# A change to a kernel

A Trainium2 kernel in Tile. Each change is traced through the code before it is run; then its result is given, and at the end why.

## The inputs

From the reference program:

~~~python
kernel_name = 'mk_seq_postln_d1_jaxref_r4_dfec09'
_drawn_inputs = setup_inputs
def setup_inputs(seed: int=0):
    np.random.seed(seed)
    _w = jnp.asarray
    def _L0_attn_setup():
        import jax, jax.numpy as jnp
        import numpy as np
        B, T, C = (4, 512, 256)
        NUM_HEADS = 16
        OUT_DIM = 256
        HEAD_DIM = OUT_DIM // NUM_HEADS
        key = jax.random.key(seed)
        kx, kk, kq, kv, kp = jax.random.split(key, 5)
        return {'x': jax.random.normal(kx, (B, T, C), dtype=jnp.float32), 'W_key': jax.random.normal(kk, (OUT_DIM, C), dtype=jnp.float32), 'W_query': jax.random.normal(kq, (OUT_DIM, C), dtype=jnp.float32), 'W_value': jax.random.normal(kv, (OUT_DIM, C), dtype=jnp.float32), 'W_proj': jax.random.normal(kp, (OUT_DIM, OUT_DIM), dtype=jnp.float32)}
    _L0_attn_in = _L0_attn_setup()
    def _L0_ffn_setup():
        import jax, jax.numpy as jnp
        import numpy as np
        DIM = 256
        NUM_EXPERTS = 8
        HIDDEN = 1024
        CAP_FACTOR = 2.0
        B, S = (4, 512)
        key = jax.random.key(seed)
        ks = jax.random.split(key, 6)
        scale_r = 1.0 / np.sqrt(DIM)
        scale_1 = 1.0 / np.sqrt(DIM)
        scale_2 = 1.0 / np.sqrt(HIDDEN)
        return {'x': jax.random.normal(ks[0], (B, S, DIM), dtype=jnp.float32), 'router_w': jax.random.uniform(ks[1], (NUM_EXPERTS, DIM), jnp.float32, -scale_r, scale_r), 'w1': jax.random.uniform(ks[2], (NUM_EXPERTS, DIM, HIDDEN), jnp.float32, -scale_1, scale_1), 'b1': jax.random.uniform(ks[3], (NUM_EXPERTS, HIDDEN), jnp.float32, -scale_1, scale_1), 'w2': jax.random.uniform(ks[4], (NUM_EXPERTS, HIDDEN, DIM), jnp.float32, -scale_2, scale_2), 'b2': jax.random.uniform(ks[5], (NUM_EXPERTS, DIM), jnp.float32, -scale_2, scale_2)}
    _L0_ffn_in = _L0_ffn_setup()
    _d = {'L0_attn_x': _L0_attn_in['x'], 'L0_attn_W_key': _L0_attn_in['W_key'], 'L0_attn_W_query': _L0_attn_in['W_query'], 'L0_attn_W_value': _L0_attn_in['W_value'], 'L0_attn_W_proj': _L0_attn_in['W_proj'], 'L0_ffn_router_w': _L0_ffn_in['router_w'], 'L0_ffn_w1': _L0_ffn_in['w1'], 'L0_ffn_b1': _L0_ffn_in['b1'], 'L0_ffn_w2': _L0_ffn_in['w2'], 'L0_ffn_b2': _L0_ffn_in['b2']}
    _x0 = _d['L0_attn_x']
    _d['L0_attn_x'] = jax.random.normal(jax.random.fold_in(jax.random.key(seed), 1), (8, 512, 256), dtype=_x0.dtype)
    del _x0
    return _d
def setup_inputs(seed=0):
    import zlib
    import numpy as np
    out = dict(_drawn_inputs(seed))
    spreads = {}
    factors = {'L0_ffn_b1': 8.0, 'L0_ffn_b2': 8.0}
    for name, (base, spread) in spreads.items():
        noise = np.random.default_rng([zlib.crc32(name.encode()), seed]).standard_normal(out[name].shape)
        drawn = base * np.exp(spread * noise) if base else spread * noise
        out[name] = jnp.asarray(drawn.astype(out[name].dtype))
    for name, factor in factors.items():
        out[name] = (out[name] * factor).astype(out[name].dtype)
    return out
~~~

## The kernel

This version passes the check below.

~~~python
from contextlib import ExitStack
import concourse.bass as bass
import concourse.tile as tile
from concourse import mybir
from concourse.masks import make_identity
from concourse._compat import with_exitstack
F32 = mybir.dt.float32
F32R = mybir.dt.float32r
BF16 = mybir.dt.bfloat16
U32 = mybir.dt.uint32
I32 = mybir.dt.int32
AF = mybir.ActivationFunctionType
ALU = mybir.AluOpType
AX = mybir.AxisListType
PSUM = bass.MemoryType.PSUM
DRAM = bass.MemoryType.DRAM
B, T, C = 8, 512, 256
H, HD = 16, 16
E, HID = 8, 1024
CAP = 129
HB = B // 2
HCAP = HB * CAP
NA, NB = 4 * 128, 5 * 104
EPS = 1e-5
NEG = -1.0e30
@with_exitstack
def attn_moe_kernel(ctx: ExitStack, tc: tile.TileContext, x, xT, wqT, wkT, wvT, wpT, rwT, w1, b1t, w2, b2, out):
    nc = tc.nc
    f = lambda ap: ap.bitcast(F32)
    def mm(*a, **k):
        return tc.keep_in_program_order(nc.tensor.matmul(*a, **k))
    def tp(*a, **k):
        return tc.keep_in_program_order(nc.tensor.transpose(*a, **k))
    keep = tc.keep_in_program_order
    def after(i, j):
        d = mybir.DependencyInfo(mybir.DependencyClass.NoSync, mybir.DependencyReason.DATA)
        tc.add_manual_dep(i.ins, j.ins.name, d, reason="after")
    const = ctx.enter_context(tc.tile_pool(name="const", bufs=1))
    dram = ctx.enter_context(tc.tile_pool(name="dram", bufs=1, space=DRAM))
    ident = const.tile([128, 128], F32, name="ident")
    make_identity(nc, ident)
    mask = const.tile([128, T], F32, name="mask")
    nc.gpsimd.memset(mask, 0.0)
    nc.gpsimd.affine_select(
        out=mask[:, T - 128 :],
        in_=mask[:, T - 128 :],
        pattern=[[-1, 128]],
        compare_op=ALU.is_ge,
        fill=NEG,
        base=0,
        channel_multiplier=1,
    )
    mhalf = const.tile([128, 4], F32, name="mhalf")
    nc.gpsimd.memset(mhalf, -0.5)
    SC = const.tile([128, 4, B * E], F32, name="SC")
    IDX = [const.tile([128, 8 * n], U32, name=f"IDX{n}") for n in (4, 5)]
    GT = [const.tile([128, 8 * n], F32, name=f"GT{n}") for n in (4, 5)]
    b1s = const.tile([128, E * 8], F32, name="b1s")
    x1d = dram.tile([B * T, C], F32, name="x1d")
    accd = dram.tile([B * T, C], F32, name="accd")
    lists = [[dram.tile([E, HCAP], F32, name=f"list{k}{h}") for h in range(2)] for k in range(2)]
    def split(eng_hi, eng_lo, src, hi, lo):
        if eng_hi is nc.scalar:
            nc.scalar.copy(hi, src)
        else:
            eng_hi.tensor_copy(hi, src)
        eng_lo.tensor_tensor(lo, src, f(hi), ALU.subtract)
    dsb = ctx.enter_context(tc.tile_pool(name="dsb", bufs=1))
    mps = ctx.enter_context(tc.tile_pool(name="mps", bufs=2, space=PSUM))
    pools = {}
    def open_pool(nm, **k):
        cm = tc.tile_pool(name=nm, bufs=1, **k)
        pools[nm] = (cm, cm.__enter__())
        return pools[nm][1]
    def close_pool(nm):
        pools.pop(nm)[0].__exit__(None, None, None)
    asb = open_pool("asb")
    ain = open_pool("ain", side="right")
    pp = open_pool("aps", space=PSUM)
    W = {}
    def weight(name, src, tag, pool):
        raw = dsb.tile([128, 2, C], F32, tag=tag, name=f"wraw_{name}")
        nc.sync.dma_start(raw, src.rearrange("(c p) o -> p c o", p=128))
        hi = pool.tile([128, 2, C], F32R, name=f"wh_{name}")
        lo = pool.tile([128, 2, C], F32R, name=f"wl_{name}")
        split(nc.vector, nc.vector, raw, hi, lo)
        W[name] = (hi, lo)
    zero = dsb.tile([128, 32], F32, name="zero")
    nc.vector.memset(zero, 0.0)
    one = dsb.tile([128, 32], F32, name="one")
    nc.vector.memset(one, 1.0)
    rw = dsb.tile([128, 2, 32], F32, name="rw")
    nc.vector.memset(rw, 0.0)
    LEAD = 2.5
    NST = 6
    QS = [asb.tile([128, 2, T], F32R, name=f"qs{i}") for i in range(NST)]
    KS = [asb.tile([128, 2, T], F32R, name=f"ks{i}") for i in range(NST)]
    VA = [asb.tile([128, 4, H, HD, 2], F32, name=f"va{i}") for i in range(2)]
    def clear(i):
        for t in (QS[i], KS[i]):
            nc.gpsimd.memset(t.bitcast(F32), 0.0)
    st, F = {}, {}
    todo = []
    def at(t, u):
        todo.append((t, len(todo), u))
    for i in range(NST):
        at(-75 + i if i < 4 else -40 + 2 * i, lambda i=i: clear(i))
    for i in range(2):
        at((-70, -30)[i], lambda i=i: nc.gpsimd.memset(VA[i], 1.0))
    at(-79, lambda: weight("q", wqT, "oc", ain))
    at(-78, lambda: weight("k", wkT, "rc", ain))
    at(-77, lambda: weight("v", wvT, "r", ain))
    at(-10, lambda: weight("p", wpT, "xn", dsb))
    at(-10, lambda: nc.sync.dma_start(rw[:, :, 0:E], rwT.rearrange("(c p) e -> p c e", p=128)))
    at(-10, lambda: nc.sync.dma_start(b1s, b1t))
    def stage_a(b):
        S = st[b] = {}
        def load():
            xt = ain.tile([128, 2, T], F32, tag="xt", name=f"xt{b}")
            xh = ain.tile([128, 2, T], F32R, tag="xh", name=f"xh{b}")
            xl = ain.tile([128, 2, T], F32R, tag="xl", name=f"xl{b}")
            v = xT[b].rearrange("(c p) t -> p c t", p=128)
            nc.sync.dma_start(xt, v)
            S["x"] = (xt, xh, xl)
        def xsplit(c):
            def go():
                xt, xh, xl = S["x"]
                split(nc.scalar, nc.vector if b == 0 else nc.gpsimd, xt[:, c, :], xh[:, c, :], xl[:, c, :])
            return go
        def qk(nm, oc):
            def go():
                if oc == 0:
                    S[nm] = tuple(ain.tile([128, 2, T], F32R, tag=f"{nm}{s}", name=f"{nm}{s}{b}") for s in "hl")
                _, xh, xl = S["x"]
                wh, wl = W[nm]
                ps = mps.tile([128, T], F32, tag="misc", name=f"ps_{nm}{oc}_{b}")
                n = 0
                for c in range(2):
                    for a_, b_ in ((wh, xh), (wh, xl), (wl, xh)):
                        mm(
                            ps, a_[:, c, oc * 128 : (oc + 1) * 128], b_[:, c, :], start=(n == 0), stop=(n == 5)
                        )
                        n += 1
                hi, lo = S[nm]
                split(nc.scalar, nc.vector, ps, hi[:, oc, :], lo[:, oc, :])
            return go
        def stack(nm, r):
            def go():
                i = (4 * b + r) % NST
                dst = (QS if nm == "q" else KS)[i]
                hi, lo = S[nm]
                for j, s in enumerate((hi, hi, lo) if nm == "q" else (hi, lo, hi)):
                    nc.sync.dma_start(f(dst[j:128:4, :, :]), f(s[32 * r : 32 * r + 32, :, :]))
                if nm == "q" and 4 * b + r >= NST:
                    nc.sync.dma_start(f(dst[3:128:32, :, :]), zero)
                if nm == "k" and 4 * b + r < NST:
                    nc.sync.dma_start(f(dst[3:128:32, :, :]), one)
            return go
        def v(k2):
            def go():
                va = VA[b % 2]
                _, xh, xl = S["x"]
                wh, wl = W["v"]
                ps = mps.tile([128, T], F32, tag="misc", name=f"ps_v{k2}_{b}")
                for kk in range(2):
                    kt = 2 * k2 + kk
                    n = 0
                    for c in range(2):
                        for a_, b_ in ((xh, wh), (xl, wh), (xh, wl)):
                            mm(
                                ps[:, kk * C : (kk + 1) * C],
                                a_[:, c, kt * 128 : (kt + 1) * 128],
                                b_[:, c, :],
                                start=(n == 0),
                                stop=(n == 5),
                            )
                            n += 1
                nc.scalar.copy(
                    va[:, 2 * k2 : 2 * k2 + 2, :, :, 0].rearrange("p k h d -> p k (h d)"),
                    ps.rearrange("p (k c) -> p k c", k=2),
                )
            return go
        t0 = 40 * b
        at(t0 - 100, load)
        at(t0 - 70, xsplit(0))
        at(t0 - 68, xsplit(1))
        for k, (nm, oc) in enumerate((("q", 0), ("q", 1), ("k", 0), ("k", 1))):
            at(t0 - 52 + 3 * k, qk(nm, oc))
        for r in range(4):
            t = t0 + max(-39 + 2 * r, 10 * r - 49)
            at(t, stack("q", r))
            at(t, stack("k", r))
        at(t0 - 34, v(0))
        at(t0 - 32, v(1))
    def stage_b(b, r):
        i = (4 * b + r) % NST
        qs, ks = QS[i], KS[i]
        S = st[b]
        def begin():
            S["mx", r] = asb.tile([128, 2, 2, 4], F32, tag="mx", bufs=2, name=f"mx{b}_{r}")
        def bank(p, segs):
            def go():
                rows = slice(64 * p, 64 * p + 64)
                ps = pp.tile([128, T], F32, tag="s1", bufs=3, name=f"s1_{b}_{r}")
                for n, (oc, qt, o) in enumerate(segs):
                    w = 128 * (qt + 1)
                    mm(
                        ps[:, o : o + w],
                        qs[rows, oc, 128 * qt : 128 * qt + 128],
                        ks[rows, oc, 0:w],
                        start=(n == 0),
                        stop=(n == len(segs) - 1),
                    )
                mx = S["mx", r]
                for oc, qt, o in segs:
                    w = 128 * (qt + 1)
                    jk = asb.tile([128, T], BF16, tag="jk", bufs=2, name=f"jk{b}_{r}")
                    nc.vector.tensor_tensor_reduce(
                        out=jk[:, 0:w],
                        in0=ps[:, o : o + w],
                        in1=mask[:, T - w :],
                        scale=-1.0,
                        scalar=-NEG,
                        op0=ALU.add,
                        op1=ALU.min,
                        accum_out=mx[:, p, oc, qt : qt + 1],
                    )
            return go
        t0 = 10 * (4 * b + r - LEAD) + 0.3
        at(t0, begin)
        for p in range(2):
            u = [bank(p, [(oc, 3, 0)]) for oc in range(2)]
            u += [bank(p, [(oc, 2, 0), (oc, 0, 384)]) for oc in range(2)]
            u.append(bank(p, [(0, 1, 0), (1, 1, 256)]))
            for k, v in enumerate(u):
                at(t0 + 5 * p + k, v)
        def fin():
            mx = S["mx", r].rearrange("p a o q -> p a (o q)")
            nm = asb.tile([128, 2, 2, 8], F32R, tag="nm", bufs=2, name=f"nm{b}_{r}")
            nc.vector.tensor_copy(nm[:, :, 0, :], mx)
            nc.vector.tensor_tensor(nm[:, :, 1, :], mx, f(nm[:, :, 0, :]), ALU.subtract)
            S["nm", r] = nm
        def fin2():
            nm = S["nm", r]
            pt = mps.tile([128, T], F32, tag="misc", name=f"pt{b}_{r}")
            tp(pt[0:32, 0:128], f(nm).rearrange("p a l k -> p (a l k)"), ident)
            nmt = asb.tile([32, 128], F32R, tag="nmt", bufs=2, name=f"nmt{b}_{r}")
            nc.scalar.copy(nmt, pt[0:32, 0:128])
            nc.sync.dma_start(f(qs[3:128:32, :, :]), f(nmt))
        at(t0 + 9.5, fin)
        at(t0 + 14, fin2)
    def stage_c(b, r):
        i = (4 * b + r) % NST
        qs, ks = QS[i], KS[i]
        S = st[b]
        P = {}
        def bank(g, k, p, segs):
            def go():
                rows = slice(64 * p, 64 * p + 64)
                if k == 0:
                    n = 2 if g == 2 else 4
                    P[g] = asb.tile([128, n, T], F32, tag=f"P{g}", bufs=1, name=f"P{b}_{r}_{g}")
                ps = pp.tile([128, T], F32, tag="s2", bufs=2, name=f"s2_{b}_{r}")
                for n, (oc, kt, o) in enumerate(segs):
                    w = T - 128 * kt
                    mm(
                        ps[:, o : o + w],
                        ks[rows, oc, 128 * kt : 128 * kt + 128],
                        qs[rows, oc, 128 * kt : T],
                        start=(n == 0),
                        stop=(n == len(segs) - 1),
                    )
                nc.scalar.activation(P[g][:, k, :], ps, AF.Exp, scale=2.0**-10)
            return go
        def sel(g, step, o):
            def go():
                v = P[g].rearrange("p k (a t) -> p (k a) t", t=step)[:, :, o : o + 128]
                F["sel"] = nc.gpsimd.affine_select(
                    out=v,
                    in_=v,
                    pattern=[[0, v.shape[1]], [1, 128]],
                    compare_op=ALU.is_ge,
                    fill=0.0,
                    base=0,
                    channel_multiplier=-1,
                )
            return go
        def av(kt):
            def go():
                va = VA[b % 2]
                if kt == 0:
                    S["av"] = pp.tile([128, T], F32, tag="av", bufs=1, name=f"av{b}_{r}")
                ps = S["av"]
                w = T - 128 * kt
                g, o = ((0, 0), (1, 0), (2, None), (1, 384))[kt]
                for j in range(4):
                    oc, p = j // 2, j % 2
                    k, o_ = (p, 256 * oc) if kt == 2 else (2 * p + oc, o)
                    mm(
                        ps[32 * j : 32 * j + 32, 128 * kt : T],
                        va[:, kt, 4 * r + j, :, :].rearrange("p d a -> p (d a)"),
                        P[g][:, k, o_ : o_ + w],
                        start=(kt == 0),
                        stop=(kt == 2),
                    )
                if kt == 2:
                    o32 = asb.tile([128, T], F32, tag="o32", bufs=2, name=f"o32_{b}_{r}")
                    nc.scalar.copy(o32, ps)
                    if r == 0:
                        S["oc"] = dsb.tile([128, 2, T], F32, tag="oc", bufs=1, name=f"oc{b}")
                        S["rs"] = dsb.tile([128, 64], F32, tag="rs", bufs=2, name=f"rs{b}")
                    nc.sync.dma_start(S["oc"][64 * (r % 2) : 64 * (r % 2) + 64, r // 2, :], o32[0:128:2, :])
                    nc.sync.dma_start(S["rs"][32 * r : 32 * r + 32, :], o32[1:128:32, :])
            return go
        t0 = 10 * (4 * b + r)
        for p in range(2):
            for oc in range(2):
                k = 2 * p + oc
                at(t0 + k, bank(0, k, p, [(oc, 0, 0)]))
                at(t0 + 4 + k, bank(1, k, p, [(oc, 1, 0), (oc, 3, 384)]))
            at(t0 + 8 + p, bank(2, p, p, [(0, 2, 0), (1, 2, 256)]))
        at(t0 + 3.1, sel(0, 512, 0))
        at(t0 + 7.1, sel(1, 512, 0))
        at(t0 + 7.2, sel(1, 512, 384))
        at(t0 + 9.1, sel(2, 256, 0))
        at(t0 + 6.6, av(0))
        at(t0 + 11.6, av(1))
        at(t0 + 12.1, av(3))
        at(t0 + 14.1, av(2))
    def stage_d(b):
        S = st[b]
        def recip():
            S["xn"] = dsb.tile([128, 4, C], F32, tag="xn", bufs=1, name=f"xn{b}")
            nc.sync.dma_start(S["xn"], x[b].rearrange("(j p) c -> p j c", p=128))
            rr = dsb.tile([128, 64], F32, tag="rr", bufs=2, name=f"rr{b}")
            nc.vector.reciprocal(rr, S["rs"])
            rh = dsb.tile([16, T], F32, tag="rh", bufs=1, name=f"rh{b}")
            nc.sync.dma_start(rh, rr)
            rc = dsb.tile([128, 2, T], F32, tag="rc", bufs=1, name=f"rc{b}")
            for oc in range(2):
                s = rh[8 * oc : 8 * oc + 8, :]
                src = bass.AP(tensor=s.tensor, offset=s.offset, ap=[[s.ap[0][0], 8], [0, 16], [1, T]])
                nc.sync.dma_start(rc[:, oc, :], src)
            S["rc"] = rc
        def norm(oc):
            def go():
                if oc == 0:
                    S["a"] = tuple(
                        dsb.tile([128, 2, T], F32R, tag=f"a{k}", bufs=1, name=f"a{k}{b}") for k in "hl"
                    )
                    S["r"] = dsb.tile([128, 4, C], F32, tag="r", bufs=1, name=f"r{b}")
                a = S["oc"][:, oc, :]
                ah, al = S["a"]
                eng = nc.vector if b == B - 1 else nc.gpsimd
                eng.tensor_tensor(a, a, S["rc"][:, oc, :], ALU.mult)
                split(nc.scalar, eng, a, ah[:, oc, :], al[:, oc, :])
            return go
        def proj(t2):
            def go():
                ah, al = S["a"]
                wh, wl = W["p"]
                ps = mps.tile([128, T], F32, tag="misc", name=f"ps_p{t2}_{b}")
                for tt in range(2):
                    t = 2 * t2 + tt
                    n = 0
                    for c in range(2):
                        for a_, b_ in ((ah, wh), (al, wh), (ah, wl)):
                            mm(
                                ps[:, tt * C : (tt + 1) * C],
                                a_[:, c, t * 128 : (t + 1) * 128],
                                b_[:, c, :],
                                start=(n == 0),
                                stop=(n == 5),
                            )
                            n += 1
                rr = S["r"].rearrange("p j c -> p (j c)")[:, t2 * 512 : t2 * 512 + 512]
                xx = S["xn"].rearrange("p j c -> p (j c)")[:, t2 * 512 : t2 * 512 + 512]
                nc.vector.scalar_tensor_tensor(rr, ps, 2.0**-8, xx, ALU.mult, ALU.add)
            return go
        def stats():
            S["ln"] = ln_stats(dsb, S["r"], f"a{b}")
        def x1j(j):
            def go():
                if j == 0:
                    S["x1"] = dsb.tile([128, 4, C], F32, tag="x1", bufs=1, name=f"x1_{b}")
                ln_apply(nc.vector if b == B - 1 else nc.gpsimd, S["ln"], S["r"], S["x1"], j)
            return go
        def store():
            v = lambda d: d[b * T : (b + 1) * T, :].rearrange("(j p) c -> p j c", p=128)
            nc.sync.dma_start(v(x1d), S["x1"])
            nc.sync.dma_start(v(accd), S["x1"])
        def x1t(c):
            def go():
                if c == 0:
                    S["x1t"] = dsb.tile([128, 2, T], F32, tag="rc", bufs=1, name=f"x1t{b}")
                ps = mps.tile([128, T], F32, tag="misc", name=f"ps_t{c}_{b}")
                for j in range(4):
                    tp(ps[:, 128 * j : 128 * j + 128], S["x1"][:, j, 128 * c : 128 * c + 128], ident)
                nc.scalar.copy(S["x1t"][:, c, :], ps)
            return go
        def router():
            ps = mps.tile([128, T], F32, tag="misc", name=f"ps_r{b}")
            for c in range(2):
                for j in range(4):
                    mm(
                        ps[32 * j : 32 * j + 32, 0:128],
                        rw[:, c, :],
                        S["x1t"][:, c, 128 * j : 128 * j + 128],
                        start=(c == 0),
                        stop=(c == 1),
                    )
            lg = dsb.tile([128, 128], F32, tag="lg", bufs=2, name=f"lg{b}")
            nc.scalar.copy(lg, ps[:, 0:128])
            S["lg"] = lg
        def gates():
            lg = S["lg"]
            pt = mps.tile([128, T], F32, tag="misc", name=f"ps_rt{b}")
            tp(pt[:, 0:128], lg, ident)
            l = pt[:, 0:128].rearrange("p (j e) -> p j e", e=32)[:, :, 0:E]
            m = dsb.tile([128, 4], F32, tag="rm", bufs=2, name=f"rm{b}")
            d = dsb.tile([128, 4, E], F32, tag="rd", bufs=2, name=f"rd{b}")
            s = dsb.tile([128, 4], F32, tag="rsm", bufs=2, name=f"rsm{b}")
            bc = lambda t: t.unsqueeze(2).to_broadcast([128, 4, E])
            nc.vector.tensor_reduce(m, l, AX.X, ALU.max)
            nc.vector.tensor_tensor(d, l, bc(m), ALU.subtract)
            nc.scalar.activation(d, d, AF.Exp)
            nc.vector.tensor_reduce(s, d, AX.X, ALU.add)
            nc.vector.reciprocal(s, s)
            nc.vector.tensor_tensor(SC[:, :, E * b : E * b + E], d, bc(s), ALU.mult)
        t0 = 40 * b + 40
        last = b == B - 1
        at(t0 + 4.5, recip)
        at(t0 + 11, norm(0))
        at(t0 + 13, norm(1))
        at(t0 + (15 if last else 22), proj(0))
        at(t0 + (16 if last else 25), proj(1))
        at(t0 + (16.5 if last else 26), stats)
        for j in range(4):
            at(t0 + (19 if last else 29.6 + j), x1j(j))
        at(t0 + (21 if last else 33), store)
        at(t0 + (24 if last else 36), x1t(0))
        at(t0 + (25 if last else 37), x1t(1))
        at(t0 + (26.5 if last else 39), router)
        at(t0 + (28 if last else 41), gates)
    def ln_stats(pool, r, nm, behind=None):
        stt = pool.tile([128, 4, 6], F32, tag="bst", bufs=2, name=f"bst_{nm}")
        mv = pool.tile([128, 4, 2], F32, tag="bmv", bufs=2, name=f"bmv_{nm}")
        rs = pool.tile([128, 4], F32, tag="brs", bufs=2, name=f"brs_{nm}")
        nmn = pool.tile([128, 4], F32, tag="bnm", bufs=2, name=f"bnm_{nm}")
        for j in range(4):
            i = nc.vector.bn_stats(stt[:, j, :], r[:, j, :])
            if behind is not None:
                after(i, behind)
            nc.vector.bn_aggr(mv[:, j, :], stt[:, j, :])
        nc.vector.tensor_scalar(rs, mv[:, :, 1], EPS, None, ALU.add)
        nc.vector.tensor_scalar(nmn, mv[:, :, 0], -1.0, None, ALU.mult)
        nc.gpsimd.tensor_tensor(rs, rs, mhalf, ALU.pow)
        return nmn, rs
    def ln_apply(eng, ln, r, o, j):
        nmn, rs = ln
        eng.tensor_scalar(o[:, j, :], r[:, j, :], nmn[:, j : j + 1], rs[:, j : j + 1], ALU.add, ALU.mult)
    def top(half, t0, dt, t1):
        R = HB * E
        NR = (CAP + 7) // 8
        K = {}
        def begin():
            ps = mps.tile([128, T], F32, tag="misc", name=f"ps_sc{half}")
            for j in range(4):
                tp(ps[0:R, 128 * j : 128 * j + 128], SC[:, j, R * half : R * half + R], ident)
            K["s"] = dsb.tile([R, T], F32, tag="tk_s", name=f"tk_s{half}")
            nc.scalar.copy(K["s"], ps[0:R, :])
            K["v"] = dsb.tile([R, NR * 8], F32, tag="tk_v", name=f"tk_v{half}")
            K["i"] = dsb.tile([R, NR * 8], U32, tag="tk_i", name=f"tk_i{half}")
            io = dsb.tile([R, 1], I32, tag="tk_io", name=f"tk_io{half}")
            nc.gpsimd.iota(io, pattern=[[0, 1]], base=R * half, channel_multiplier=1)
            nc.vector.tensor_scalar(io, io, 3, 9, ALU.logical_shift_right, ALU.logical_shift_left)
            K["o"] = dsb.tile([R, 1], F32, tag="tk_o", name=f"tk_o{half}")
            nc.vector.tensor_copy(K["o"], io)
        def round_(n):
            def go():
                w = slice(8 * n, 8 * n + 8)
                keep(nc.vector.max(K["v"][:, w], K["s"]))
                keep(nc.vector.max_index(K["i"][:, w], K["v"][:, w], K["s"]))
                if n + 1 < NR:
                    keep(nc.vector.match_replace(K["s"], K["v"][:, w], K["s"], -1.0))
            return go
        def fin():
            fi = dsb.tile([R, NR * 8], F32, tag="tk_f", name=f"tk_f{half}")
            nc.vector.tensor_copy(fi, K["i"])
            nc.vector.tensor_scalar(fi, fi, K["o"], None, ALU.add)
            for k, src in enumerate((fi, K["v"])):
                nc.sync.dma_start(
                    lists[k][half].rearrange("e (b s) -> b e s", b=HB), src[:, 0:CAP]
                )
            K["rl"] = []
            for k in range(2):
                nt, w = (4, 128) if half == 0 else (5, 104)
                rl = dsb.tile([8 * nt, w], F32, tag="tk_rl", bufs=2, name=f"rl{k}{half}")
                la, lb = lists[k]
                if half == 0:
                    for t in range(nt):
                        nc.sync.dma_start(rl[t : 8 * nt : nt, :], la[:, CAP * t : CAP * t + w])
                else:
                    with nc.allow_non_contiguous_dma(reason="the last token of each batch"):
                        nc.sync.dma_start(rl[0 : 8 * nt : nt, 0:HB], la[:, CAP - 1 : HCAP : CAP])
                    nc.sync.dma_start(rl[0 : 8 * nt : nt, HB:w], lb[:, 0 : w - HB])
                    for t in range(1, nt):
                        nc.sync.dma_start(rl[t : 8 * nt : nt, :], lb[:, w * t - HB : w * t - HB + w])
                K["rl"].append(rl)
        def fin2():
            nt, w = (4, 128) if half == 0 else (5, 104)
            for rl, dst in zip(K["rl"], (IDX, GT)):
                pt = mps.tile([128, T], F32, tag="misc", name=f"ps_rl{half}")
                tp(pt[0:w, 0 : 8 * nt], rl, ident[0 : 8 * nt, 0 : 8 * nt])
                nc.vector.tensor_copy(dst[half][0:w, :], pt[0:w, 0 : 8 * nt])
        at(t0, begin)
        for n in range(NR):
            at(t0 + 1 + dt * n, round_(n))
        at(t0 + 1 + dt * NR, fin)
        at(t1, fin2)
    def open_weights():
        close_pool("ain")
        F["w"] = open_pool("fw", side="right")
    def open_experts():
        close_pool("aps")
        close_pool("asb")
        F["sb"] = open_pool("fsb")
        F["ps"] = open_pool("fps", space=PSUM)
    units = [(0, e, 0, 4) for e in range(E - 2)] + [(1, e, 0, 5) for e in range(E)]
    units += [(0, E - 2, 0, 4), (0, E - 1, 2, 4), (0, E - 1, 0, 2)]
    NU = len(units)
    NT, TW = (4, 5), (128, 104)
    def rows(h, t):
        return (t + 1 if h == 0 else B) * T
    def load_w(u, q):
        def go():
            e = units[u][1]
            r1 = F["w"].tile([128, 2, 256], F32, tag="r1", bufs=2, name=f"r1_{u}_{q}")
            r2 = F["w"].tile([128, 2, C], F32, tag="r2", bufs=2, name=f"r2_{u}_{q}")
            nc.sync.dma_start(r1, w1[e, :, 256 * q : 256 * q + 256].rearrange("(c p) h -> p c h", p=128))
            nc.sync.dma_start(r2, w2[e, 256 * q : 256 * q + 256, :].rearrange("(k p) c -> p k c", p=128))
            F["raw", u, q] = (r1, r2)
        return go
    def split_w(u, q):
        def go():
            w = []
            for nm, raw in zip(("w1", "w2"), F["raw", u, q]):
                hi, lo = (F["w"].tile([128, 2, 256], F32R, tag=f"{nm}{k}", bufs=4, name=f"{nm}{k}_{u}_{q}") for k in "hl")
                split(nc.scalar, nc.vector, raw, hi, lo)
                w += [hi, lo]
            F["w", u, q] = w
        return go
    def gather(u):
        h, e, t0, t1 = units[u]
        xg = []
        for t in range(t0, t1):
            g = F["w"].tile([128, C], F32, tag="xg", bufs=10, name=f"xg{u}_{t}")
            c = NT[h] * e + t
            i = nc.gpsimd.indirect_dma_start(
                out=g[: TW[h], :],
                out_offset=None,
                in_=x1d[0 : rows(h, t), :],
                in_offset=bass.IndirectOffsetOnAxis(ap=IDX[h][: TW[h], c : c + 1], axis=0),
            )
            if u:
                after(i, F["sel"])
            xg.append(g)
        F["xg", u] = xg
        b2s = F["w"].tile([128, C], F32, tag="b2s", bufs=2, name=f"b2s_{u}")
        nc.sync.dma_start(b2s, b2[e : e + 1, :].to_broadcast([128, C]))
        F["b2", u] = b2s
    def blocks(u):
        h, _, t0, t1 = units[u]
        n = (t1 - t0) * TW[h]
        k = (n + 511) // 512
        return [(n // k * i, n // k) for i in range(k)]
    def tok(u, c):
        def go():
            h, e, ta, tb = units[u]
            n = tb - ta
            if c == 0:
                F["x", u] = tuple(
                    F["w"].tile([128, 2, NB], F32R, tag=f"xe{k}", bufs=2, name=f"xe{k}{u}") for k in "hl"
                )
            xh, xl = F["x", u]
            w = TW[h]
            for t0, t1 in ((0, min(n, 4)), (4, n)):
                if t0 >= n:
                    continue
                ps = mps.tile([128, T], F32, tag="misc", name=f"tr{u}_{c}")
                for t in range(t0, t1):
                    tp(
                        ps[:, (t - t0) * w : (t - t0 + 1) * w],
                        F["xg", u][t][:w, 128 * c : 128 * c + 128],
                        ident[:w, :w],
                    )
                cs = slice(t0 * w, t1 * w)
                split(nc.scalar, nc.vector, ps[:, 0 : (t1 - t0) * w], xh[:, c, cs], xl[:, c, cs])
        return go
    def up(u, hc):
        def go():
            h, e, t0, t1 = units[u]
            xh, xl = F["x", u]
            w1h, w1l = F["w", u, hc // 2][0:2]
            hs = slice(128 * (hc % 2), 128 * (hc % 2) + 128)
            sb = F["sb"]
            g = sb.tile([128, NB], F32, tag="g", bufs=2, name=f"g{u}_{hc}")
            hh = sb.tile([128, NB], F32R, tag="hh", bufs=4, name=f"hh{u}_{hc}")
            hl = sb.tile([128, NB], F32R, tag="hl", bufs=4, name=f"hl{u}_{hc}")
            for o, w in blocks(u):
                ps = F["ps"].tile([128, T], F32, tag="up", bufs=3, name=f"up{u}_{hc}")
                n = 0
                for c in range(2):
                    for a_, b_ in ((w1h, xh), (w1h, xl), (w1l, xh)):
                        mm(ps[:, 0:w], a_[:, c, hs], b_[:, c, o : o + w], start=(n == 0), stop=(n == 5))
                        n += 1
                for d in (hh, g):
                    nc.scalar.activation(d[:, o : o + w], ps[:, 0:w], AF.Gelu, bias=b1s[:, 8 * e + hc : 8 * e + hc + 1])
            w = (t1 - t0) * TW[h]
            F["hl"] = nc.vector.tensor_tensor(hl[:, 0:w], g[:, 0:w], f(hh[:, 0:w]), ALU.subtract)
            F["h", u, hc] = (hh, hl)
        return go
    def down(u, hc):
        def go():
            h, e, t0, t1 = units[u]
            n = t1 - t0
            hh, hl = F["h", u, hc]
            w2h, w2l = F["w", u, hc // 2][2:4]
            if hc == 0:
                F["acc", u] = [
                    F["ps"].tile([128, 2, C], F32, tag="acc", bufs=3, name=f"acc{u}_{k}") for k in range((n + 1) // 2)
                ]
            w = TW[h]
            for t in range(n):
                acc = F["acc", u][t // 2]
                first = hc == 0 and t % 2 == 0
                last = hc == 7 and (t % 2 == 1 or t + 1 == n)
                for k, (a_, b_) in enumerate(((hh, w2h), (hl, w2h), (hh, w2l))):
                    mm(
                        acc[:w, t % 2, :],
                        a_[:, t * w : (t + 1) * w],
                        b_[:, hc % 2, :],
                        start=(first and k == 0),
                        stop=(last and k == 2),
                    )
        return go
    def combine(u):
        def go():
            h, e, t0, t1 = units[u]
            w = TW[h]
            for t in reversed(range(t0, t1)) if u >= NU - 3 else range(t0, t1):
                c = NT[h] * e + t
                y = F["sb"].tile([128, C], F32, tag="y", bufs=5, name=f"y{u}_{t}")
                acc = F["acc", u][(t - t0) // 2][:w, (t - t0) % 2, :]
                nc.vector.tensor_tensor(y[:w, :], acc, F["b2", u][:w, :], ALU.add)
                if u >= NU - 2:
                    F["y", t] = y
                    continue
                nc.scalar.mul(y[:w, :], y[:w, :], GT[h][:w, c : c + 1])
                nc.gpsimd.indirect_dma_start(
                    out=accd[0 : rows(h, t), :],
                    out_offset=bass.IndirectOffsetOnAxis(ap=IDX[h][:w, c : c + 1], axis=0),
                    in_=y[:w, :],
                    in_offset=None,
                    compute_op=ALU.add,
                )
        return go
    def spread_setup():
        F["io"] = F["sb"].tile([128, T], F32, name="tok_io")
        ii = F["sb"].tile([128, T], I32, name="tok_ii")
        nc.gpsimd.iota(ii, pattern=[[1, T]], base=0, channel_multiplier=0)
        nc.gpsimd.tensor_copy(F["io"], ii)
    def spread_gates(t):
        def go():
            c = 4 * (E - 1) + t
            p = F["sb"].tile([128, 1], F32, tag="pos", bufs=4, name=f"pos{t}")
            nc.vector.tensor_copy(p, IDX[0][:, c : c + 1])
            nc.vector.tensor_scalar(p, p, -float(T * t), None, ALU.add)
            oh = F["sb"].tile([128, T], F32, tag="oh", bufs=4, name=f"oh{t}")
            nc.vector.tensor_scalar(oh, F["io"], p, GT[0][:, c : c + 1], ALU.is_equal, ALU.mult)
            F["oh", t] = oh
        return go
    def last_norm(b):
        S = {}
        def load():
            if b < HB:
                S["r"] = F["sb"].tile([128, 4, C], F32, tag="fr", bufs=4, name=f"fin{b}")
            else:
                S["r"] = dsb.tile([128, 4, C], F32, tag=("oc", "r", "rc", "xn")[b % 4], name=f"fin{b}")
            nc.sync.dma_start(S["r"], accd[b * T : (b + 1) * T, :].rearrange("(j p) c -> p j c", p=128))
        def go():
            r = S["r"]
            if b < HB:
                for k in range(2):
                    ps = F["ps"].tile([128, 2, C], F32, tag="up", bufs=3, name=f"sp{b}_{k}")
                    for j in range(2):
                        jj = 2 * k + j
                        mm(ps[:, j, :], F["oh", b][:, 128 * jj : 128 * jj + 128], F["y", b], start=(j == 0), stop=(j == 1))
                    nc.vector.tensor_tensor(r[:, 2 * k : 2 * k + 2, :], r[:, 2 * k : 2 * k + 2, :], ps, ALU.add)
            o = F["sb"].tile([128, 4, C], F32, tag="fo", bufs=4, name=f"fo{b}")
            ln = ln_stats(dsb, r, f"f{b}", F["hl"])
            nmn, rs = ln
            nmr = dsb.tile([128, 4], F32, tag="fnm", bufs=2, name=f"fnm{b}")
            nc.gpsimd.tensor_tensor(nmr, nmn, rs, ALU.mult)
            for j in range(4):
                if j == 3:
                    ln_apply(nc.gpsimd, ln, r, o, j)
                else:
                    nc.scalar.activation(o[:, j, :], r[:, j, :], AF.Identity, bias=nmr[:, j : j + 1], scale=rs[:, j : j + 1])
            nc.sync.dma_start(out[b].rearrange("(j p) c -> p j c", p=128), o)
        return load, go
    for b in range(B):
        stage_a(b)
        for r in range(4):
            stage_b(b, r)
            stage_c(b, r)
        stage_d(b)
    TA = 40 * B - 10 + 15
    UW = 22
    TF = [TA + 1]
    for _, _, t0, t1 in units:
        TF.append(TF[-1] + UW * min(t1 - t0, 4) / 4)
    top(0, 203, 5.5, TA - 15)
    top(1, 349, 3, TF[5] - 5)
    at(40 * (B - 1) - 31, open_weights)
    at(TA, open_experts)
    for u in range(NU):
        T0 = TF[u]
        n = units[u][3] - units[u][2]
        dt, LAG = (2.7, 2) if n > 2 else (1.35, 3)
        at(TA - 12 if u == 0 else T0 - 14, lambda u=u: gather(u))
        for c in range(2):
            at(TA - 5 + c if u == 0 else T0 - 6 + 1.3 * c, tok(u, c))
        for hc in range(8):
            at(T0 + dt * hc, up(u, hc))
            at(T0 + dt * (hc + LAG) + dt / 2, down(u, hc))
        at(T0 + dt * (7 + LAG + 0.5) + 0.1, combine(u))
        for q in range(4):
            if u and units[u][:2] == units[u - 1][:2]:
                at(T0 - 0.1, lambda u=u, q=q: F.__setitem__(("w", u, q), F["w", u - 1, q]))
            elif u:
                at(T0 + 2 * dt * q - 20, load_w(u, q))
                at(T0 + 2 * dt * q - 12, split_w(u, q))
            else:
                at(TA - 45 + 6 * q, load_w(u, q))
                at(TA - 38 + 6 * q, split_w(u, q))
    T0 = TF[NU - 3]
    at(T0, spread_setup)
    for t in range(HB):
        at(T0 + 2 + 4 * t, spread_gates(t))
    for b in range(B):
        load, go = last_norm(b)
        k = b - HB if b >= HB else HB - 1 - b
        at(T0 + (19.5 + k if b >= HB else (30.5, 33.5, 36.5, 39.5)[k]), load)
        at(T0 + (23 + 3 * k if b >= HB else (37.5, 39.5, 48, 48.1)[k]), go)
    for _, _, u in sorted(todo, key=lambda v: v[:2]):
        u()
    for nm in ("fps", "fsb", "fw"):
        close_pool(nm)
def kernel(**inputs):
    import numpy as np
    import concourse.bacc as bacc
    from concourse.bass_utils import run_bass_kernel_spmd
    a = {k: np.asarray(v) for k, v in inputs.items()}
    ct = np.ascontiguousarray
    x = a["L0_attn_x"]
    def pairs(w):
        return ct(w.reshape(4, 2, 32, C).transpose(1, 0, 2, 3).reshape(C, C).T)
    host = {
        "x": x,
        "xT": x.transpose(0, 2, 1),
        "wqT": pairs(a["L0_attn_W_query"]),
        "wkT": pairs(a["L0_attn_W_key"]),
        "wvT": a["L0_attn_W_value"].T,
        "wpT": a["L0_attn_W_proj"].T,
        "rwT": a["L0_ffn_router_w"].T,
        "w1": a["L0_ffn_w1"],
        "b1t": a["L0_ffn_b1"].reshape(E, 8, 128).transpose(2, 0, 1).reshape(128, E * 8),
        "w2": a["L0_ffn_w2"],
        "b2": a["L0_ffn_b2"],
    }
    nc = bacc.Bacc("TRN2", target_bir_lowering=False, num_devices=1)
    arrays, args = {}, []
    for name, arr in host.items():
        arr = ct(arr)
        arrays[f"in_{name}"] = arr
        args.append(nc.dram_tensor(f"in_{name}", arr.shape, mybir.dt.from_np(arr.dtype), kind="ExternalInput").ap())
    o = nc.dram_tensor("out_0", (B, T, C), F32, kind="ExternalOutput").ap()
    with tile.TileContext(nc, schedule_with_timeline_sim=True) as tc:
        attn_moe_kernel(tc, *args, o)
    r = run_bass_kernel_spmd(nc, [arrays], core_ids=[0])
    return r.results[0]["out_0"]
~~~

## The check

Each version is built for the chip and then run in the instruction-level simulator with its race detector on. The run must end, and the outputs must be finite and agree with the reference within bounds. A version can fail by a data race, a semaphore race, a deadlock, NaN or inf, wrong values, a read of memory that it has not written, or a refusal by the build. The simulator fills memory that was never written with NaN and refuses most reads of bytes that still belong to an earlier tile. Tile gives a tile its slot at its first write; tiles of one tag take their slots in the order in which the code first writes them, while other ready work may be reordered; a deadlock over slots is found when the kernel is built.

## Change 1, to the kernel above

~~~diff
--- before.py
+++ after.py
@@ -20,7 +20,8 @@
 CAP = 129
 HB = B // 2
 HCAP = HB * CAP
-NA, NB = 4 * 128, 5 * 104
+NT = (4, 5)
+NB = 4 * 128 + 2 * HB
 EPS = 1e-5
 NEG = -1.0e30
 @with_exitstack
@@ -233,7 +234,7 @@
             u += [bank(p, [(oc, 2, 0), (oc, 0, 384)]) for oc in range(2)]
             u.append(bank(p, [(0, 1, 0), (1, 1, 256)]))
             for k, v in enumerate(u):
-                at(t0 + 5 * p + k, v)
+                at(t0 + 2 * k + p, v)
         def fin():
             mx = S["mx", r].rearrange("p a o q -> p a (o q)")
             nm = asb.tile([128, 2, 2, 8], F32R, tag="nm", bufs=2, name=f"nm{b}_{r}")
@@ -295,7 +296,7 @@
                 g, o = ((0, 0), (1, 0), (2, None), (1, 384))[kt]
                 for j in range(4):
                     oc, p = j // 2, j % 2
-                    k, o_ = (p, 256 * oc) if kt == 2 else (2 * p + oc, o)
+                    k, o_ = (p, 256 * oc) if kt == 2 else (2 * oc + p, o)
                     mm(
                         ps[32 * j : 32 * j + 32, 128 * kt : T],
                         va[:, kt, 4 * r + j, :, :].rearrange("p d a -> p (d a)"),
@@ -315,7 +316,7 @@
         t0 = 10 * (4 * b + r)
         for p in range(2):
             for oc in range(2):
-                k = 2 * p + oc
+                k = 2 * oc + p
                 at(t0 + k, bank(0, k, p, [(oc, 0, 0)]))
                 at(t0 + 4 + k, bank(1, k, p, [(oc, 1, 0), (oc, 3, 384)]))
             at(t0 + 8 + p, bank(2, p, p, [(0, 2, 0), (1, 2, 256)]))
@@ -493,26 +494,26 @@
                     lists[k][half].rearrange("e (b s) -> b e s", b=HB), src[:, 0:CAP]
                 )
             K["rl"] = []
+            nt = NT[half]
             for k in range(2):
-                nt, w = (4, 128) if half == 0 else (5, 104)
-                rl = dsb.tile([8 * nt, w], F32, tag="tk_rl", bufs=2, name=f"rl{k}{half}")
+                rl = dsb.tile([8 * nt, 128], F32, tag="tk_rl", bufs=2, name=f"rl{k}{half}")
                 la, lb = lists[k]
-                if half == 0:
-                    for t in range(nt):
-                        nc.sync.dma_start(rl[t : 8 * nt : nt, :], la[:, CAP * t : CAP * t + w])
-                else:
+                if half == 1:
+                    nc.vector.memset(rl, 0.0)
+                for t in range(4):
+                    o = CAP * t if half == 0 else 128 * t
+                    nc.sync.dma_start(rl[t : 8 * nt : nt, :], lists[k][half][:, o : o + 128])
+                if half == 1:
                     with nc.allow_non_contiguous_dma(reason="the last token of each batch"):
-                        nc.sync.dma_start(rl[0 : 8 * nt : nt, 0:HB], la[:, CAP - 1 : HCAP : CAP])
-                    nc.sync.dma_start(rl[0 : 8 * nt : nt, HB:w], lb[:, 0 : w - HB])
-                    for t in range(1, nt):
-                        nc.sync.dma_start(rl[t : 8 * nt : nt, :], lb[:, w * t - HB : w * t - HB + w])
+                        nc.sync.dma_start(rl[4 : 8 * nt : nt, 0:HB], la[:, CAP - 1 : HCAP : CAP])
+                    nc.sync.dma_start(rl[4 : 8 * nt : nt, HB : 2 * HB], lb[:, 4 * 128 : HCAP])
                 K["rl"].append(rl)
         def fin2():
-            nt, w = (4, 128) if half == 0 else (5, 104)
+            nt = NT[half]
             for rl, dst in zip(K["rl"], (IDX, GT)):
                 pt = mps.tile([128, T], F32, tag="misc", name=f"ps_rl{half}")
-                tp(pt[0:w, 0 : 8 * nt], rl, ident[0 : 8 * nt, 0 : 8 * nt])
-                nc.vector.tensor_copy(dst[half][0:w, :], pt[0:w, 0 : 8 * nt])
+                tp(pt[:, 0 : 8 * nt], rl, ident[0 : 8 * nt, 0 : 8 * nt])
+                nc.vector.tensor_copy(dst[half], pt[:, 0 : 8 * nt])
         at(t0, begin)
         for n in range(NR):
             at(t0 + 1 + dt * n, round_(n))
@@ -529,14 +530,16 @@
     units = [(0, e, 0, 4) for e in range(E - 2)] + [(1, e, 0, 5) for e in range(E)]
     units += [(0, E - 2, 0, 4), (0, E - 1, 2, 4), (0, E - 1, 0, 2)]
     NU = len(units)
-    NT, TW = (4, 5), (128, 104)
+    def width(h, t):
+        return 2 * HB if h == 1 and t == 4 else 128
     def rows(h, t):
         return (t + 1 if h == 0 else B) * T
     def load_w(u, q):
         def go():
             e = units[u][1]
             r1 = F["w"].tile([128, 2, 256], F32, tag="r1", bufs=2, name=f"r1_{u}_{q}")
-            r2 = F["w"].tile([128, 2, C], F32, tag="r2", bufs=2, name=f"r2_{u}_{q}")
+            pool, n = (F["sb"], 6) if units[u][0] else (F["w"], 2)
+            r2 = pool.tile([128, 2, C], F32, tag="r2", bufs=n, name=f"r2_{u}_{q}")
             nc.sync.dma_start(r1, w1[e, :, 256 * q : 256 * q + 256].rearrange("(c p) h -> p c h", p=128))
             nc.sync.dma_start(r2, w2[e, 256 * q : 256 * q + 256, :].rearrange("(k p) c -> p k c", p=128))
             F["raw", u, q] = (r1, r2)
@@ -557,10 +560,10 @@
             g = F["w"].tile([128, C], F32, tag="xg", bufs=10, name=f"xg{u}_{t}")
             c = NT[h] * e + t
             i = nc.gpsimd.indirect_dma_start(
-                out=g[: TW[h], :],
+                out=g[: width(h, t), :],
                 out_offset=None,
                 in_=x1d[0 : rows(h, t), :],
-                in_offset=bass.IndirectOffsetOnAxis(ap=IDX[h][: TW[h], c : c + 1], axis=0),
+                in_offset=bass.IndirectOffsetOnAxis(ap=IDX[h][: width(h, t), c : c + 1], axis=0),
             )
             if u:
                 after(i, F["sel"])
@@ -571,7 +574,7 @@
         F["b2", u] = b2s
     def blocks(u):
         h, _, t0, t1 = units[u]
-        n = (t1 - t0) * TW[h]
+        n = sum(width(h, t) for t in range(t0, t1))
         k = (n + 511) // 512
         return [(n // k * i, n // k) for i in range(k)]
     def tok(u, c):
@@ -583,19 +586,16 @@
                     F["w"].tile([128, 2, NB], F32R, tag=f"xe{k}", bufs=2, name=f"xe{k}{u}") for k in "hl"
                 )
             xh, xl = F["x", u]
-            w = TW[h]
-            for t0, t1 in ((0, min(n, 4)), (4, n)):
-                if t0 >= n:
-                    continue
-                ps = mps.tile([128, T], F32, tag="misc", name=f"tr{u}_{c}")
-                for t in range(t0, t1):
-                    tp(
-                        ps[:, (t - t0) * w : (t - t0 + 1) * w],
-                        F["xg", u][t][:w, 128 * c : 128 * c + 128],
-                        ident[:w, :w],
-                    )
-                cs = slice(t0 * w, t1 * w)
-                split(nc.scalar, nc.vector, ps[:, 0 : (t1 - t0) * w], xh[:, c, cs], xl[:, c, cs])
+            ps = mps.tile([128, T], F32, tag="misc", name=f"tr{u}_{c}")
+            for t in range(min(n, 4)):
+                tp(ps[:, 128 * t : 128 * t + 128], F["xg", u][t][:, 128 * c : 128 * c + 128], ident)
+            w = 128 * min(n, 4)
+            split(nc.scalar, nc.vector, ps[:, 0:w], xh[:, c, 0:w], xl[:, c, 0:w])
+            if c == 1 and n == 5:
+                ps = mps.tile([128, 2, 8], F32, tag="misc", name=f"tr{u}_8")
+                for k in range(2):
+                    tp(ps[:, k, :], F["xg", u][4][:8, 128 * k : 128 * k + 128], ident[:8, :8])
+                split(nc.scalar, nc.vector, ps, xh[:, :, w:NB], xl[:, :, w:NB])
         return go
     def up(u, hc):
         def go():
@@ -604,7 +604,7 @@
             w1h, w1l = F["w", u, hc // 2][0:2]
             hs = slice(128 * (hc % 2), 128 * (hc % 2) + 128)
             sb = F["sb"]
-            g = sb.tile([128, NB], F32, tag="g", bufs=2, name=f"g{u}_{hc}")
+            g = sb.tile([128, NB], F32, tag="g", bufs=8, name=f"g{u}_{hc}")
             hh = sb.tile([128, NB], F32R, tag="hh", bufs=4, name=f"hh{u}_{hc}")
             hl = sb.tile([128, NB], F32R, tag="hl", bufs=4, name=f"hl{u}_{hc}")
             for o, w in blocks(u):
@@ -616,43 +616,55 @@
                         n += 1
                 for d in (hh, g):
                     nc.scalar.activation(d[:, o : o + w], ps[:, 0:w], AF.Gelu, bias=b1s[:, 8 * e + hc : 8 * e + hc + 1])
-            w = (t1 - t0) * TW[h]
+            w = sum(wd for _, wd in blocks(u))
             F["hl"] = nc.vector.tensor_tensor(hl[:, 0:w], g[:, 0:w], f(hh[:, 0:w]), ALU.subtract)
-            F["h", u, hc] = (hh, hl)
+            F["h", u, hc], F["g", u, hc] = (hh, hl), g
         return go
     def down(u, hc):
         def go():
             h, e, t0, t1 = units[u]
-            n = t1 - t0
+            n = min(t1 - t0, 4)
             hh, hl = F["h", u, hc]
             w2h, w2l = F["w", u, hc // 2][2:4]
             if hc == 0:
                 F["acc", u] = [
-                    F["ps"].tile([128, 2, C], F32, tag="acc", bufs=3, name=f"acc{u}_{k}") for k in range((n + 1) // 2)
+                    F["ps"].tile([128, 2, C], F32, tag="acc", bufs=3, name=f"acc{u}_{k}") for k in range((t1 - t0 + 1) // 2)
                 ]
-            w = TW[h]
+            w = 128
             for t in range(n):
                 acc = F["acc", u][t // 2]
                 first = hc == 0 and t % 2 == 0
                 last = hc == 7 and (t % 2 == 1 or t + 1 == n)
                 for k, (a_, b_) in enumerate(((hh, w2h), (hl, w2h), (hh, w2l))):
                     mm(
-                        acc[:w, t % 2, :],
+                        acc[:, t % 2, :],
                         a_[:, t * w : (t + 1) * w],
                         b_[:, hc % 2, :],
                         start=(first and k == 0),
                         stop=(last and k == 2),
                     )
+            if t1 == 5 and hc % 4 == 3:
+                for q in range(hc - 3, hc + 1):
+                    mm(
+                        F["acc", u][2][32 * (q % 4) : 32 * (q % 4) + 8, 0, :],
+                        F["g", u, q][:, 512:520],
+                        F["raw", u, q // 2][1][:, q % 2, :],
+                        start=(hc == 3),
+                        stop=(hc == 7),
+                    )
         return go
     def combine(u):
         def go():
             h, e, t0, t1 = units[u]
-            w = TW[h]
             for t in reversed(range(t0, t1)) if u >= NU - 3 else range(t0, t1):
                 c = NT[h] * e + t
                 y = F["sb"].tile([128, C], F32, tag="y", bufs=5, name=f"y{u}_{t}")
-                acc = F["acc", u][(t - t0) // 2][:w, (t - t0) % 2, :]
-                nc.vector.tensor_tensor(y[:w, :], acc, F["b2", u][:w, :], ALU.add)
+                acc = F["acc", u][(t - t0) // 2][:, (t - t0) % 2, :]
+                w = width(h, t)
+                nc.vector.tensor_tensor(y[:w, :], acc[:w, :], F["b2", u][:w, :], ALU.add)
+                if w < 128:
+                    for i in range(1, 4):
+                        nc.vector.tensor_tensor(y[:w, :], y[:w, :], acc[32 * i : 32 * i + w, :], ALU.add)
                 if u >= NU - 2:
                     F["y", t] = y
                     continue
@@ -705,6 +717,8 @@
             for j in range(4):
                 if j == 3:
                     ln_apply(nc.gpsimd, ln, r, o, j)
+                elif j == 2 and b < 2:
+                    ln_apply(nc.vector, ln, r, o, j)
                 else:
                     nc.scalar.activation(o[:, j, :], r[:, j, :], AF.Identity, bias=nmr[:, j : j + 1], scale=rs[:, j : j + 1])
             nc.sync.dma_start(out[b].rearrange("(j p) c -> p j c", p=128), o)
~~~

### Trace

1. The hunks in order.
- Constants: `NT` becomes global and `NB = 4 * 128 + 2 * HB` = 520.
- stage_b: the score banks interleave p at `t0 + 2 * k + p`.
- stage_c and av: P's k index becomes `2 * oc + p`.
- top: the `rl` tiles become 128 wide, with a memset, and the half-1 lists become four tiles of 128 plus one of 8. fin2 transposes all 128 columns.
- width(): replaces TW in gather, blocks and combine.
- load_w: r2 of h=1 units moves to `F["sb"]` with 6 buffers.
- tok: the fifth tile goes through a [128,2,8] PSUM tile.
- up: g goes from 2 to 8 buffers and is kept in F.
- down: fp32 matmuls for the last 8 tokens, in four PSUM quadrants. combine adds those quadrants.
- last_norm: j == 2 moves to VectorE for b < 2.

2. stage_b. For p=0, k=0..4 the times are t0, +2, .. +8; for p=1 they are +1 .. +9. `fin` stays at t0+9.5, so all mx columns are written first. Each bank() allocates its own s1 tile, so the two row groups never write one bank together.

3. stage_c. Is P read by the new numbering everywhere? j=1 gives oc=0, p=1, k=1. The bank writer with p=1, oc=0 also has k=1, at t0+1. The k==0 call (p=0, oc=0) still comes first and creates P[g]. Group 2 keeps k=p on both sides. The selects at 3.1, 7.1 and 9.1 follow the last bank of each group. Consistent.

4. top. For half 1, rl is [40,128]. `nc.vector.memset(rl, 0.0)` fills it, then rows t, t+5, .. receive `128 * t` for t=0..3, covering lb[0:512]. Row 4 takes la[128:516:129], four tokens, and lb[512:516], four tokens, so 8 of 8. For half 0, o=129t leaves exactly the token that la's strided read picks up. The transpose [40,128] to [128,40] fills dst[1] completely. The indices of one scatter belong to one expert and distinct tokens, so none repeats.

5. gather and tok. For h=1, t=4, width is 8, and `F["xg", u][4][:8, ...]` reads only gathered rows. For t<4 all 128 rows are gathered. w=512, and `xh[:, :, w:NB]` is 8 columns for both c, matching ps [128,2,8]. For unit 15, n=2 and w=256. blocks gives 520/2 = 260 twice, within a bank. No unwritten column is read.

6. down. At hc=3, q=0..3 write rows 0, 32, 64, 96 (+8) with start=True; at hc=7, q=4..7 add to the same quadrants. The Trainium skill's PSUM page says the clear covers the bank times the quadrants written, so the four starts do not clear each other. All matmuls have K=128, so no two row tiles meet in the bank. w2 chunk hc is raw q//2, row block q%2, which agrees with "(k p) c". Both operands are F32: g and r2. combine reads acc[0:8], [32:40], [64:72], [96:104], all written. Each add has one PSUM input and one SBUF input, so the rule about two SBUF inputs in different quadrants does not apply.

7. Slots. Does keeping r2 until down create a cycle? Take unit u at T0, dt 2.7. load_w(u+1, 2), at T0+12.8, is the seventh r2 tile and needs (u,0), released by down(u,3) at T0+14.85. That down needs only unit u's weights, loaded earlier. No PE work ahead of it needs load_w(u+1,2). load_w(u+2,0), at T0+24, needs (u,2), released by down(u,7) at T0+25.65. Of unit u+1's up and down steps, only up(u+1,0) and up(u+1,1) come before it, and of the weights they need only w(u+1,0). For g, up(u+1,4) at T0+32.8 follows down(u,7). acc[2] is first written at hc=3, still before the next unit's acc. No cycle.

8. `F["sb"]` opens at TA=325. The first h=1 unit loads at 458-20=438, so the key exists.

9. Space. fsb gains 6 × 2048 for r2 and 6 × 2080 for g, 24768 bytes per partition. That is not small, so the phase with const, dsb, fsb and fw open is totalled, with slots padded to 32 bytes.
- const: 512 + 2048 + 32 + 1024 + 288 + 288 + 256 = 4448.
- dsb: zero, one, rw 512; oc, rc, r, xn 16384; wh_p, wl_p 4096; rs, rr 1024; rh 2048; ah, al 8192; x1 4096; lg 1024; rm, rd, rsm 384; bst, bmv, brs, bnm 384; tk_s 2048; tk_v, tk_i, tk_f 1632; tk_io, tk_o 64; tk_rl 1024; fnm 64. Sum 42976.
- fw: r1 4096; r2 4096; four weight tags 32768; xg 10240; b2s 2048; xe pair 16640. Sum 69888.
- fsb: r2 12288; g 16640; hh, hl 16640; y 5120; tok_io, tok_ii 4096; pos 128; oh 8192; fr 16384; fo 16384. Sum 95872.

Total: 4448 + 42976 + 69888 + 95872 = 213184.

10. Limit. The Trainium skill's SBUF page gives 224 KiB active less 16 KiB of descriptor scratch, 212992 bytes. The total exceeds that by 192 bytes. As a cross-check, the earlier peak has asb in place of fsb: QS and KS 49152, VA 16384, mx 128, jk 2048, nm 256, nmt 1024, P 20480, o32 4096, together 93568. That phase totals 210880 and fits. The new fsb is 2304 bytes larger than asb, against a margin of 2112.

11. Is any counted slot avoidable? fr, fo, oh and pos come late, but a pool holds its tags for its whole life, and fsb closes only at the end. r2 in fw stays because h=0 units use it. Without the padding of the small slots (mhalf, rm, rsm, brs, bnm, tk_io, tk_o, fnm, pos: 344 bytes) the total would be 212840 and would fit by 152 bytes. So the padding decides.

12. last_norm. The VectorE ln_apply uses nmn and rs as [P,1] scalars, written by ln_stats, and computes the same formula. It is ordered by tile dependencies.

13. Weighing. Data flow, indices, PSUM groups and slot order all close; the riskiest new access, the quadrant accumulation into acc[2], closes with `start=(hc == 3)`. What remains is the SBUF total, 192 bytes over the limit with padded slots, which would be met at build before anything runs. The margin is so narrow that a pass remains possible. The forecast is a refusal for lack of space.

Verdict before the run: the build refuses it (chance of passing: 45 in 100).

### Result

The version was refused by the build.

~~~text
ValueError: Not enough space for pool "fsb" with 93.625 kb per partition, max_allocated=0 in MemoryType.SB. There was 93.28125 kb per partition left
  Pool allocated at kernel.py:74
  line 804, in kernel: attn_moe_kernel(tc, *args, o)
~~~

## Trying a fix

Steps 9 and 10 found it: "fsb" at 93.625 kb is the counted 95872 bytes. The 93.28125 kb left is 95520, so 352 bytes are missing, not 192. Dropping one of g's 8 buffers returns 2080 bytes and leaves the deferred fp32 matmuls intact.

~~~diff
--- before.py
+++ after.py
@@ -605,5 +605,5 @@
             hs = slice(128 * (hc % 2), 128 * (hc % 2) + 128)
             sb = F["sb"]
-            g = sb.tile([128, NB], F32, tag="g", bufs=8, name=f"g{u}_{hc}")
+            g = sb.tile([128, NB], F32, tag="g", bufs=7, name=f"g{u}_{hc}")
             hh = sb.tile([128, NB], F32R, tag="hh", bufs=4, name=f"hh{u}_{hc}")
             hl = sb.tile([128, NB], F32R, tag="hl", bufs=4, name=f"hl{u}_{hc}")
~~~

The pool becomes 93792 bytes and leaves 1728 free. With 7 buffers up(u,7) at T0+18.9 reuses g of hc 0, released by down(u,3) at T0+14.85; up(u+1,3) at T0+30.1 follows down(u,7) at T0+25.65. No cycle follows. The main remaining risk is a second fault in code the build had not reached, such as the quadrant sums in combine. Chance of passing: 82 in 100.

The patched version passed the check.

The patched version builds and passes, though it was not run on a chip. The patch cures the overflow: "fsb" needs 93792 bytes. The run also shows no slot deadlock with seven `g` buffers, and gives no reason for the 160 bytes missing from the trace's total. It gives up one of the six added `g` slots; dropping an `r2` slot of 2048 bytes would also cover the 352.

## Why change 1 failed

All tags of the SBUF pools open together must fit in one partition, and each tag without `offset=` costs its slot size times `bufs` for the life of its pool. That rule follows from the tile pools. When `fsb` opens, `ain`, `aps` and `asb` are closed, but `const`, `dsb` and `fw` stay open. Before the change `fsb` held 71104 bytes, so it fitted in their place; its six `r2` slots and six further `g` slots add 24768.

On a chip. The build refuses this version, so no program exists and nothing reaches a chip.

The trace in hindsight. The forecast was right. Steps 9 and 10 decided it: step 9's "fsb" sum equals the size in the message. Step 10 is false in "exceeds that by 192 bytes", as the first try says. Its "against a margin of 2112" is also wrong: 95520 − 93568 = 1952. The 160 bytes between the two are not explained by the printed tiles. Step 11's "would fit by 152 bytes" and "So the padding decides" are false: taking all 344 bytes off 352 still leaves 8 too many. Step 13 repeats the false figure in "192 bytes over the limit"; the result settles its doubt over the narrow margin. The pass of the patched version bears out step 13's view that data flow, indices, PSUM groups and slot order close, with one `g` buffer fewer.

To carry over. When a change raises `bufs` or moves a tag into a pool opened beside others, add every tag of all SBUF pools open at that moment in bytes, and treat a result within a few hundred bytes of the limit as open, since the builder may hold bytes that the printed tiles do not show.
